# A change to a kernel

A Trainium2 kernel in Tile. Each change is traced through the code before it is run; then its result is given, and at the end why.

## The inputs

The reference program's inputs, by name, type and shape:

~~~text
x: float32 [128, 128, 512]
adj: float32 [128, 128, 128]
L0_gnn_W: float32 [8, 512, 64]
L0_gnn_b: float32 [8, 64]
L0_gnn_a_self: float32 [8, 64]
L0_gnn_a_neigh: float32 [8, 64]
L1_gnn_W1: float32 [1024, 512]
L1_gnn_b1: float32 [1024]
L1_gnn_gamma: float32 [1024]
L1_gnn_beta: float32 [1024]
L1_gnn_W2: float32 [512, 1024]
L1_gnn_b2: float32 [512]
~~~

## The kernel

This version passes the check below. Lines that stand in the diff are not repeated here, as marked.

~~~python
from contextlib import ExitStack
import concourse.bass as bass
import concourse.tile as tile
from concourse import mybir
from concourse.masks import make_identity
from concourse._compat import with_exitstack
F32 = mybir.dt.float32
AF = mybir.ActivationFunctionType
ALU = mybir.AluOpType
AX = mybir.AxisListType
EPS = 1e-5
# ... lines 12 to 17 stand in the diff
    tc: tile.TileContext,
    x: bass.AP,
    adj: bass.AP,
    w0: bass.AP,
    b0: bass.AP,
    a_self: bass.AP,
    a_neigh: bass.AP,
    w1t: bass.AP,
    b1: bass.AP,
    gamma: bass.AP,
    beta: bass.AP,
    w2t: bass.AP,
    b2: bass.AP,
    out: bass.AP,
):
    nc = tc.nc
    G, N, F = x.shape
    P = 128
    DH = w1t.shape[1]
    H = 8
    U = F // H
# ... lines 39 to 65 stand in the diff
        return t
# ... lines 67 to 317 stand in the diff
):
    import numpy as np
    import concourse.bacc as bacc
    from concourse.bass_utils import run_bass_kernel_spmd
    w0 = np.asarray(L0_gnn_W)
    host = {
        "x": x,
        "adj": adj,
        "w0": w0.transpose(1, 0, 2).reshape(w0.shape[1], -1),
        "b0": np.asarray(L0_gnn_b).reshape(-1),
        "a_self": np.asarray(L0_gnn_a_self).reshape(-1),
        "a_neigh": np.asarray(L0_gnn_a_neigh).reshape(-1),
        "w1t": np.asarray(L1_gnn_W1).T,
        "b1": L1_gnn_b1,
        "gamma": L1_gnn_gamma,
        "beta": L1_gnn_beta,
        "w2t": np.asarray(L1_gnn_W2).T,
        "b2": L1_gnn_b2,
    }
    nc = bacc.Bacc("TRN2", target_bir_lowering=False, num_devices=1)
    arrays, args = {}, []
    for name, a in host.items():
        a = np.ascontiguousarray(a)
        arrays[f"in_{name}_dram"] = a
        args.append(
            nc.dram_tensor(
                f"in_{name}_dram", a.shape, mybir.dt.from_np(a.dtype), kind="ExternalInput"
            ).ap()
        )
    shape = tuple(np.shape(x))
    args.append(nc.dram_tensor("out_0_dram", shape, F32, kind="ExternalOutput").ap())
    with tile.TileContext(nc) as tc:
        kernel_body(tc, *args)
    r = run_bass_kernel_spmd(nc, [arrays], core_ids=[0])
    return r.results[0]["out_0_dram"]
~~~

## The check

Each version is built for the chip and then run in the instruction-level simulator with its race detector on. The run must end, and the outputs must be finite and agree with the reference within bounds. A version can fail by a data race, a semaphore race, a deadlock, NaN or inf, wrong values, a read of memory that it has not written, or a refusal by the build. The simulator fills memory that was never written with NaN and refuses most reads of bytes that still belong to an earlier tile. Tile gives a tile its slot at its first write; tiles of one tag take their slots in the order in which the code first writes them, while other ready work may be reordered; a deadlock over slots is found when the kernel is built. The race detector takes semaphore waits and drains, with what follows from them, as order. Queue order serves between TensorE's matmuls and transposes, except in the row-tile case below; on another engine it does not order a compute instruction's write after an earlier compute instruction's read, whatever the distance. It also counts as data races, when nothing orders them, two engines on one PSUM bank and 32-partition quadrant, reads included; two matmuls from different row tiles of one tiling mode into one bank and quadrant; and two Pool instructions in which different Q7 cores both read or both write the same 16 partitions, the cores being counted from each operand's start partition. A wait on an engine's compute instruction covers its earlier compute instructions. Most reads of SBUF or PSUM bytes last written under another tensor's name are refused, padding included.

## Change 1, to the kernel above

~~~diff
--- before.py
+++ after.py
@@ -12,6 +12,13 @@
 SLOPE = 0.2
 BIG = 1e10
 TINY = 1.1754944e-38
+def ACTV(nc, out, in_, func, **kw):
+    if func==AF.Prelu:
+        a=kw.pop('alpha')
+        nc.scalar.activation(out, in_, AF.Identity, **kw)
+        nc.vector.scalar_tensor_tensor(out, out, a, out, op0=ALU.mult, op1=ALU.max)
+    else:
+        nc.scalar.activation(out, in_, func, **kw)
 @with_exitstack
 def kernel_body(
     ctx: ExitStack,
@@ -39,27 +46,38 @@
     KF = F // P
     KH = DH // P
     HALF = 512
-    HH = HALF // N
-    assert N == P and F == HALF and DH == 2 * HALF and H == 2 * HH
-    SROW = 32
-    KE = SROW + H
+    QU = HALF // 2
+    HH = H // 2
+    assert N == P and F == HALF and DH == 2 * HALF and H * N == 2 * HALF and G % 2 == 0
+    PAIRS = G // 2
     const = ctx.enter_context(tc.tile_pool(name="const", bufs=1))
-    work = ctx.enter_context(tc.tile_pool(name="work", bufs=2))
+    work = ctx.enter_context(tc.tile_pool(name="work", bufs=1))
     small = ctx.enter_context(tc.tile_pool(name="small", bufs=4))
+    dram = ctx.enter_context(tc.tile_pool(name="dram", bufs=3, space=bass.MemoryType.DRAM))
     psum = ctx.enter_context(tc.tile_pool(name="psum", bufs=8, space=bass.MemoryType.PSUM))
     def bank(name):
         return psum.tile([P, HALF], F32, tag="bank", name=name)
     st = {}
-    def load(g):
-        s = st[g] = {}
-        s["x"] = work.tile([P, F], F32, tag="x", name=f"x_{g}", bufs=6)
-        s["a"] = work.tile([P, N], F32, tag="a", name=f"a_{g}", bufs=4)
-        nc.sync.dma_start(s["x"], x[g])
-        nc.sync.dma_start(s["a"], adj[g])
-    AHEAD = 3
+    def load(p):
+        s = st[p] = {}
+        gs = slice(2 * p, 2 * p + 2)
+        s["a"] = work.tile([P, 2, N], F32, tag="a", name=f"a_{p}", bufs=2)
+        nc.sync.dma_start(s["a"], adj[gs].rearrange("g n e -> n g e"))
+        s["w"] = work.tile([P, 2, N], F32, tag="w", name=f"w_{p}")
+        for g in range(2):
+            nc.sync.dma_start(s["w"][:, g, :], adj[2 * p + g, 0, :].partition_broadcast(P))
+        s["x"] = work.tile([P, 2, F], F32, tag="x", name=f"x_{p}", bufs=3)
+        nc.sync.dma_start(s["x"], x[gs].rearrange("g n f -> n g f"))
     load(0)
-    w0_sb = const.tile([P, KF, F], F32, name="w0_sb")
-    nc.sync.dma_start(w0_sb, w0.rearrange("(k p) c -> p k c", p=P))
+    def block(dst, ap, i, j, rows, cols):
+        nc.sync.dma_start(
+            dst, ap[i * rows:(i + 1) * rows, j * cols:(j + 1) * cols]
+            .rearrange("(k p) c -> p k c", p=P)
+        )
+    w0_sb = const.tile([P, 7, KF // 2, QU], F32, name="w0_sb")
+    w0_12 = work.tile([P, KF // 2, QU], F32, tag="y2", name="w0_12")
+    for dst, i, j in ((w0_sb[:, 0], 0, 0), (w0_12, 0, 1), (w0_sb[:, 1], 1, 0), (w0_sb[:, 2], 1, 1)):
+        block(dst, w0, i, j, F // 2, QU)
     def spread(ap, n, name):
         t = const.tile([P, n], F32, name=name)
         nc.scalar.dma_start(t, ap.partition_broadcast(P))
@@ -67,251 +85,529 @@
     an_bc = spread(a_neigh, F, "an_bc")
     as_bc = spread(a_self, F, "as_bc")
     b0_bc = spread(b0, F, "b0_bc")
-    load(1)
-    w1_sb = const.tile([P, KF, DH], F32, name="w1_sb")
-    nc.sync.dma_start(w1_sb, w1t.rearrange("(k p) c -> p k c", p=P))
-    b1_bc = spread(b1, DH, "b1_bc")
-    g_bc = spread(gamma, DH, "g_bc")
-    be_bc = spread(beta, DH, "be_bc")
     b2_bc = spread(b2, F, "b2_bc")
-    load(2)
-    w2_sb = const.tile([P, KH, F], F32, name="w2_sb")
-    nc.sync.dma_start(w2_sb, w2t.rearrange("(k p) c -> p k c", p=P))
+    bw_bc = const.tile([P, F], F32, name="bw_bc")
+    b1_sb = const.tile([P, KH], F32, name="b1_sb")
+    gb = const.tile([P, 2, KH], F32, name="gb")
+    for t, ap in ((b1_sb, b1), (gb[:, 0, :], gamma), (gb[:, 1, :], beta)):
+        nc.scalar.dma_start(t, ap.rearrange("(k p) -> p k", p=P))
+    w1_sb = const.tile([P, 7, KF // 2, HALF], F32, name="w1_sb")
+    staged = work.tile([P, 2, DH], F32, tag="h", name="staged")
+    w1_21 = staged[:, 0, :].rearrange("p (k c) -> p k c", k=KF // 2)
+    for dst, i, j in ((w1_sb[:, 0], 0, 0), (w1_21, 0, 1), (w1_sb[:, 1], 1, 0), (w1_sb[:, 2], 1, 1)):
+        block(dst, w1t, i, j, F // 2, HALF)
+    w2_sb = const.tile([P, 7, KH // 2, QU + 1], F32, name="w2_sb")
+    w2_12 = staged[:, 1, :].rearrange("p (k c) -> p k c", k=KH // 2)
+    w2_blocks = ((w2_sb[:, 0, :, :QU], 0, 0), (w2_12, 0, 1), (w2_sb[:, 1, :, :QU], 1, 0),
+                 (w2_sb[:, 2, :, :QU], 1, 1))
+    for dst, i, j in w2_blocks:
+        block(dst, w2t, i, j, DH // 2, QU)
     ident = const.tile([P, P], F32, name="ident")
     make_identity(nc, ident)
-    mhalf = const.tile([P, 1], F32, name="mhalf")
+    mhalf = const.tile([P, 2], F32, name="mhalf")
     nc.gpsimd.memset(mhalf, -0.5)
-    wa = const.tile([P, KF, KE], F32, name="wa")
-    nc.gpsimd.memset(wa, 0.0)
-    for a_bc, c0 in ((an_bc, 0), (as_bc, SROW)):
-        for k in range(KF):
-            prod = work.tile([P, H, U], F32, tag="prod", name=f"prod_{c0}_{k}")
-            nc.vector.tensor_mul(prod.rearrange("p h u -> p (h u)"), w0_sb[:, k, :], a_bc)
-            nc.vector.tensor_reduce(wa[:, k, c0:c0 + H], prod, AX.X, ALU.add)
-    lhs_aug, rhs_aug = [], []
-    for n in range(2):
-        l = const.tile([KE, N], F32, name=f"lhs_aug{n}")
-        nc.gpsimd.memset(l[0:SROW], 1.0)
-        r = const.tile([KE, H, N], F32, name=f"rhs_aug{n}")
-        nc.gpsimd.memset(r[0:SROW], 0.0)
-        nc.gpsimd.tensor_copy(
-            r[SROW:KE], ident[SROW:KE, SROW:KE].unsqueeze(2).to_broadcast([H, H, N])
-        )
-        lhs_aug.append(l)
-        rhs_aug.append(r)
-    def rstd_of(var, name):
-        ve = small.tile([P, 1], F32, tag="ve", name=f"ve_{name}")
-        nc.vector.tensor_scalar(ve, var, EPS, None, op0=ALU.add)
-        rs = small.tile([P, 1], F32, tag="rs", name=f"rs_{name}")
-        nc.gpsimd.tensor_tensor(rs, ve, mhalf, op=ALU.pow)
-        return rs
-    def moments(t, n, name):
-        q = n // HALF
-        stats = small.tile([P, q, 6], F32, tag=f"stats{q}", name=f"stats_{name}")
-        for i in range(q):
-            nc.vector.bn_stats(stats[:, i, :], t[:, i * HALF:(i + 1) * HALF])
-        mv = small.tile([P, 2], F32, tag="mv", name=f"mv_{name}")
-        nc.vector.bn_aggr(mv, stats.rearrange("p q s -> p (q s)"))
-        return mv
-    def s1_transpose(g):
-        s = st[g]
-        pt = bank(f"pt_{g}")
-        for k in range(KF):
-            nc.tensor.transpose(pt[:, k * P:(k + 1) * P], s["x"][:, k * P:(k + 1) * P], ident)
-        pa = bank(f"pa_{g}")
-        nc.tensor.transpose(pa[:, :N], s["a"], ident)
-        xT = s["xT"] = work.tile([P, KF, N], F32, tag="xT", name=f"xT_{g}")
-        nc.scalar.copy(xT.rearrange("p k n -> p (k n)"), pt)
-        hT = s["hT"] = work.tile([P, N], F32, tag="hT", name=f"hT_{g}")
-        deg = small.tile([P, 1], F32, tag="deg", name=f"deg_{g}")
+    mean1 = const.tile([P, 1], F32, name="mean1")
+    nc.gpsimd.memset(mean1, 1.0 / DH)
+    fts = []
+    for i in range(2):
+        t = const.tile([P, 2, H, U + 1], F32, name=f"ft{i}")
+        nc.gpsimd.memset(t[:, :, :, U:], 1.0)
+        fts.append(t)
+    def second_sums(eng, w, b12):
+        b11, b21, b22, t4, t1, t2, t3 = (w[i] for i in range(7))
+        eng.tensor_tensor(t1, b12, b11, op=ALU.subtract)
+        eng.tensor_tensor(t2, b22, t1, op=ALU.subtract)
+        eng.tensor_tensor(t3, b22, b12, op=ALU.subtract)
+        eng.tensor_tensor(t4, b21, t2, op=ALU.subtract)
+    def prepare_first():
+        second_sums(nc.vector, [w0_sb[:, i] for i in range(7)], w0_12)
+    def prepare_hidden():
+        a11, a12, a22, s1, s2, s3, s4 = (w1_sb[:, i] for i in range(7))
+        nc.gpsimd.tensor_tensor(s1, w1_21, a22, op=ALU.add)
+        nc.gpsimd.tensor_tensor(s2, s1, a11, op=ALU.subtract)
+        nc.gpsimd.tensor_tensor(s3, a11, w1_21, op=ALU.subtract)
+        nc.gpsimd.tensor_tensor(s4, a12, s2, op=ALU.subtract)
+    def prepare_output():
+        gbs = const.tile([P, KH, 2], F32, name="gbs")
+        nc.vector.tensor_scalar(gbs[:, :, 0], gb[:, 0, :], 1.0 / DH, None, op0=ALU.mult)
+        nc.vector.tensor_copy(gbs[:, :, 1], gb[:, 1, :])
+        pv = [bank(f"pv{j}") for j in range(2)]
+        for blk, i, j in w2_blocks:
+            for k in range(KH // 2):
+                nc.tensor.matmul(
+                    pv[j][:2, :QU], gbs[:, i * KH // 2 + k, :], blk[:, k, :],
+                    start=(i == 0 and k == 0), stop=(i == 1 and k == KH // 2 - 1),
+                )
+        sums = const.tile([2, F], F32, name="sums")
+        for j in range(2):
+            nc.vector.tensor_copy(sums[:, j * QU:(j + 1) * QU], pv[j][:2, :QU])
+        sums_d = dram.tile([2, F], F32, tag="sums_d", name="sums_d")
+        nc.scalar.dma_start(sums_d, sums)
+        gw = work.tile([P, F], F32, tag="y2", name="gw")
+        for c, t in ((0, gw), (1, bw_bc)):
+            nc.scalar.dma_start(t, sums_d[c].partition_broadcast(P))
+        for blk, i, j in w2_blocks:
+            for k in range(KH // 2):
+                c = i * KH // 2 + k
+                nc.vector.scalar_tensor_tensor(
+                    blk[:, k, :], blk[:, k, :], gb[:, 0, c:c + 1], gw[:, j * QU:(j + 1) * QU],
+                    op0=ALU.mult, op1=ALU.subtract,
+                )
+        second_sums(nc.vector, [w2_sb[:, i, :, :QU] for i in range(7)], w2_12)
+        for i in (0, 1, 5):
+            nc.vector.memset(w2_sb[:, i, :, QU:], 1.0 / DH)
+    steps = []
+    def step(lag, time):
+        def keep(fn):
+            steps.append((time, len(steps), lag, fn))
+            return fn
+        return keep
+    def at(lag, time, fn, *args):
+        step(lag, time)(lambda p, s: fn(p, s, *args))
+    def chain(kind, lag, times, multiply, w, extra=0):
+        tag = f"chain{w}"
+        def product(p, s, i):
+            where, start = {1: ("X", 1), 2: ("Y", 1), 6: ("X", 0), 5: ("W", 1), 7: ("X", 0),
+                            4: ("X", 0), 3: ("W", 0)}[i]
+            if start:
+                s[kind, where] = bank(f"{kind}{where}_{p}")
+            multiply(s, i, s[kind, where], start)
+        def copy(p, s, i):
+            n = w + (extra if i < 2 else 0)
+            t = s[kind, i] = work.tile([P, w + (w == QU)], F32, tag=f"{tag}_{i}", name=f"{kind}{i}_{p}")
+            nc.scalar.copy(t[:, :n], s[kind, "X"][:, :n])
+        for i, t in zip((1, 2, 6, 5, 7, 4, 3), times):
+            at(lag, t, product, i)
+        for i, t in enumerate(times[7:]):
+            at(lag, t, copy, i)
+    @step(0, 33.0)
+    def nodes(p, s):
+        a = s["a"]
+        dd = small.tile([P, 2], F32, tag="dd", name=f"dd_{p}")
+        junk = work.tile([P, N], F32, tag="junk", name=f"junk_{p}")
+        for g in range(2):
+            nc.vector.scalar_tensor_tensor(
+                junk, a[:, g, :], 0.0, s["w"][:, g, :], op0=ALU.not_equal, op1=ALU.mult,
+                accum_out=dd[:, g:g + 1],
+            )
+        dn = small.tile([P, 2], F32, tag="dn", name=f"dn_{p}")
+        nc.vector.tensor_scalar(dn, dd, TINY, None, op0=ALU.max)
+        nc.vector.reciprocal(dn, dn)
+        nc.vector.scalar_tensor_tensor(dn, dd, 0.0, dn, op0=ALU.is_gt, op1=ALU.mult)
+        s["hD"] = work.tile([P, 2, N], F32, tag="hD", name=f"hD_{p}")
+        for g in range(2):
+            nc.vector.tensor_scalar(
+                s["hD"][:, g, :], a[:, g, :], 0.0, dn[:, g:g + 1], op0=ALU.not_equal, op1=ALU.mult
+            )
+    @step(0, 36.0)
+    def mask(p, s):
+        s["neg"] = work.tile([P, 2, N], F32, tag="neg", name=f"neg_{p}", bufs=2)
+        nc.gpsimd.tensor_scalar(s["neg"], s["a"], -1.0, BIG, op0=ALU.add, op1=ALU.mult)
+    @step(1, 1.75)
+    def transposes(p, s):
+        s["pt"] = []
+        for g in range(2):
+            t = bank(f"pt_{p}_{g}")
+            for k in range(KF):
+                nc.tensor.transpose(
+                    t[:, k * P:(k + 1) * P], s["x"][:, g, k * P:(k + 1) * P], ident
+                )
+            s["pt"].append(t)
+        s["pa"] = bank(f"pa_{p}")
+        for i, t in enumerate((s["a"], s["hD"])):
+            for g in range(2):
+                c = (2 * i + g) * N
+                nc.tensor.transpose(s["pa"][:, c:c + N], t[:, g, :], ident)
+    def x_evict(p, s, g):
+        if g == 0:
+            s["xT"] = work.tile([P, 2, KF, N], F32, tag="xT", name=f"xT_{p}")
+        nc.scalar.copy(s["xT"][:, g].rearrange("p k n -> p (k n)"), s["pt"][g])
+    at(1, 2.6, x_evict, 0)
+    at(1, 3.2, x_evict, 1)
+    @step(1, 3.8)
+    def d_evict(p, s):
+        s["hDT"] = work.tile([P, 2, N], F32, tag="hDT", name=f"hDT_{p}")
+        nc.scalar.copy(s["hDT"].rearrange("p g n -> p (g n)"), s["pa"][:, 2 * N:])
+    @step(1, 3.3)
+    def edges(p, s):
+        deg = small.tile([P, 2], F32, tag="deg", name=f"deg_{p}")
+        hT = work.tile([P, 2, N], F32, tag="hT", name=f"hT_{p}")
+        for g in range(2):
+            nc.vector.tensor_scalar(
+                hT[:, g, :], s["pa"][:, g * N:(g + 1) * N], 0.0, None, op0=ALU.not_equal,
+                op1=ALU.add, accum_out=deg[:, g:g + 1],
+            )
+        nc.vector.tensor_scalar(deg, deg, 1.0, None, op0=ALU.max)
+        nc.vector.reciprocal(deg, deg)
+        s["hB"] = work.tile([P, 2, N], F32, tag="hB", name=f"hB_{p}")
+        for g in range(2):
+            nc.vector.tensor_scalar(
+                s["hB"][:, g, :], hT[:, g, :], deg[:, g:g + 1], None, op0=ALU.mult
+            )
+    @step(1, 24.94)
+    def propagator(p, s):
+        s["pd"] = bank(f"pd_{p}")
+        for g in range(2):
+            nc.tensor.matmul(
+                s["pd"][:, g * N:(g + 1) * N], s["hB"][:, g, :], s["hDT"][:, g, :],
+                start=True, stop=True,
+            )
+    @step(1, 25.8)
+    def r_evict(p, s):
+        s["R"] = work.tile([P, 2, N], F32, tag="R", name=f"R_{p}", bufs=3)
+        nc.scalar.copy(s["R"].rearrange("p g n -> p (g n)"), s["pd"][:, :2 * N])
+    def first_sums(s, key, name, a, i, engine, tag):
+        if i == 0:
+            shape = list(a[0][0].shape)
+            s[key] = work.tile([P, 4] + shape[1:], F32, tag=tag, name=name)
+        t = s[key]
+        in0, in1, op = (
+            (a[1][0], a[1][1], ALU.add), (t[:, 0], a[0][0], ALU.subtract),
+            (a[0][0], a[1][0], ALU.subtract), (a[0][1], t[:, 1], ALU.subtract),
+        )[i]
+        engine.tensor_tensor(t[:, i], in0, in1, op=op)
+    def halves(t, n):
+        return [[t[:, g, :n], t[:, g, n:]] for g in range(2)]
+    def x_sums(p, s, i):
+        first_sums(s, "xS", f"xS_{p}", halves(s["xT"], KF // 2), i, nc.gpsimd, "xS")
+    for i in range(4):
+        at(1, 10.4 + 0.65 * i, x_sums, i)
+    def rows_product(s, i, a, sums, w, n, nk, extra, to, start):
+        lhs = {1: a[0][0], 2: a[0][1], 3: sums[:, 3], 4: a[1][1], 5: sums[:, 0], 6: sums[:, 1],
+               7: sums[:, 2]}[i]
+        rhs = w[:, {1: 0, 2: 1, 3: 2, 4: 3, 5: 4, 6: 5, 7: 6}[i]]
+        n += extra if i in (1, 2, 6) else 0
+        for k in range(nk):
+            nc.tensor.matmul(
+                to[:, :n], lhs[:, k, :], rhs[:, k, :n], start=bool(start) and k == 0,
+                stop=(k == nk - 1), skip_group_check=True,
+            )
+    def feature(s, i, to, start):
+        rows_product(s, i, halves(s["xT"], KF // 2), s["xS"], w0_sb, QU, KF // 2, 0, to, start)
+    chain("pf", 1, (17.06, 17.94, 18.81, 19.69, 20.56, 23.19, 24.06, 18.0, 19.75, 21.55),
+          feature, QU)
+    def by_head(t):
+        return t[:, :QU].rearrange("p (h u) -> p h u", h=HH)
+    def f_sum(p, s, g, j, i, where):
+        ft = s["ft"] = fts[p % 2]
+        dst = ft[:, g, j * HH:(j + 1) * HH, :U]
+        if i is None:
+            nc.scalar.copy(dst, by_head(s["pf", where]))
+        else:
+            nc.vector.tensor_tensor(dst, by_head(s["pf", i]), by_head(s["pf", where]), op=ALU.add)
+    at(1, 18.95, f_sum, 0, 0, 0, "Y")
+    at(1, 22.1, f_sum, 1, 1, 2, "W")
+    at(1, 25.0, f_sum, 0, 1, 1, "W")
+    at(1, 25.4, f_sum, 1, 0, None, "X")
+    def product(p, s, g, c):
+        if (g, c) == (0, 0):
+            s["sc"] = small.tile([P, 2, 2, H], F32, tag="sc", name=f"sc_{p}")
+        t = s["prod", g, c] = work.tile([P, H, U], F32, tag="prod", name=f"prod_{p}_{g}{c}", bufs=2)
+        nc.gpsimd.tensor_tensor(
+            t, s["ft"][:, g, :, :U], (an_bc, as_bc)[c].rearrange("p (h u) -> p h u", h=H),
+            op=ALU.mult,
+        )
+    def score(p, s, g, c):
+        nc.vector.tensor_reduce(s["sc"][:, c, g, :], s["prod", g, c], AX.X, ALU.add)
+    at(1, 25.5, product, 0, 0)
+    at(1, 26.8, product, 1, 0)
+    at(1, 28.0, product, 0, 1)
+    at(1, 29.3, product, 1, 1)
+    at(1, 27.0, score, 0, 0)
+    at(1, 28.3, score, 1, 0)
+    at(1, 31.0, score, 0, 1)
+    at(1, 31.8, score, 1, 1)
+    @step(1, 32.35)
+    def transpose_scores(p, s):
+        s["pr"] = bank(f"pr_{p}")
+        nc.tensor.transpose(
+            s["pr"][:2 * H, :N], s["sc"][:, 0].rearrange("p g h -> p (g h)"), ident
+        )
+    @step(1, 32.6)
+    def spread_rows(p, s):
+        rows = work.tile([2 * H, N], F32, tag="rows", name=f"rows_{p}")
+        nc.vector.tensor_copy(rows, s["pr"][:2 * H, :N])
+        rd = dram.tile([2, H, N], F32, tag="rd", name=f"rd_{p}")
+        nc.sync.dma_start(rd.rearrange("g h n -> (g h) n"), rows)
+        s["nb"] = work.tile([P, 2, H, N], F32, tag="nb", name=f"nb_{p}")
+        for g in range(2):
+            nc.sync.dma_start(
+                s["nb"][:, g].rearrange("p h n -> p (h n)"),
+                rd[g].rearrange("h n -> (h n)").partition_broadcast(P),
+            )
+    def masked(p, s, g, q):
+        t = s["nb"][:, g, q * HH:(q + 1) * HH, :]
+        nc.gpsimd.tensor_tensor(
+            t, t, s["neg"][:, g, None, :].to_broadcast([P, HH, N]), op=ALU.add
+        )
+    def leaky(p, s, g, q):
+        for h in range(q * HH, (q + 1) * HH):
+            t = s["nb"][:, g, h, :]
+            ACTV(nc, t, t, AF.Prelu, bias=s["sc"][:, 1, g, h:h + 1], alpha=SLOPE)
+    def largest(p, s, g, q):
+        if (g, q) == (0, 0):
+            s["nm"] = small.tile([P, 2, H], F32, tag="nm", name=f"nm_{p}")
+        hs = slice(q * HH, (q + 1) * HH)
+        nc.vector.tensor_reduce(
+            s["nm"][:, g, hs], s["nb"][:, g, hs, :], AX.X, ALU.max, negate=True
+        )
+    def exponential(p, s, g, q):
+        for h in range(q * HH, (q + 1) * HH):
+            t = s["nb"][:, g, h, :]
+            ACTV(nc, t, t, AF.Exp, bias=s["nm"][:, g, h:h + 1])
+    for (g, q), tm, tl, tx, te in (
+        ((0, 0), 0.0, 3.9, 5.5, 12.5), ((0, 1), 1.3, 5.8, 7.6, 13.8),
+        ((1, 0), 3.9, 7.2, 10.5, 15.1), ((1, 1), 5.2, 9.2, 11.5, 16.4),
+    ):
+        at(2, tm, masked, g, q)
+        at(2, tl, leaky, g, q)
+        at(2, tx, largest, g, q)
+        at(2, te, exponential, g, q)
+    @step(2, 21.44)
+    def e_transpose(p, s):
+        for g in range(2):
+            for q in range(2):
+                t = s["pet", g, q] = bank(f"pet_{p}_{g}{q}")
+                for h in range(HH):
+                    nc.tensor.transpose(
+                        t[:, h * N:(h + 1) * N], s["nb"][:, g, q * HH + h, :], ident
+                    )
+    def e_evict(p, s, g, q):
+        if (g, q) == (0, 0):
+            s["eT"] = work.tile([P, 2, H, N], F32, tag="eT", name=f"eT_{p}")
+        copy = (nc.scalar.copy, nc.vector.tensor_copy)[q]
+        copy(
+            s["eT"][:, g, q * HH:(q + 1) * HH, :].rearrange("p h n -> p (h n)"), s["pet", g, q]
+        )
+    at(2, 22.3, e_evict, 0, 0)
+    at(2, 22.6, e_evict, 0, 1)
+    at(2, 23.3, e_evict, 1, 0)
+    at(2, 23.4, e_evict, 1, 1)
+    def attend(p, s, g):
+        for q in range(2):
+            t = s["pav", g, q] = bank(f"pav_{p}_{g}{q}")
+            for h in range(HH):
+                nc.tensor.matmul(
+                    t[:, h * (U + 1):(h + 1) * (U + 1)], s["eT"][:, g, q * HH + h, :],
+                    s["ft"][:, g, q * HH + h, :], start=True, stop=True,
+                )
+    at(2, 25.4, attend, 0)
+    at(2, 27.1, attend, 1)
+    def attended(p, s, g):
+        if g == 0:
+            s["y"] = work.tile([P, 2, F], F32, tag="y", name=f"y_{p}")
+        rden = small.tile([P, 2, HH], F32, tag="rden", name=f"rden_{p}_{g}")
+        for q in range(2):
+            t = s["pav", g, q][:, :HH * (U + 1)].rearrange("p (h u) -> p h u", h=HH)
+            nc.vector.reciprocal(rden[:, q, :], t[:, :, U])
+            nc.vector.tensor_tensor(
+                s["y"][:, g, q * QU:(q + 1) * QU].rearrange("p (h u) -> p h u", h=HH),
+                t[:, :, :U], rden[:, q, :].unsqueeze(2).to_broadcast([P, HH, U]), op=ALU.mult,
+            )
+    at(2, 27.7, attended, 0)
+    at(2, 29.1, attended, 1)
+    def add_bias(p, s, g):
+        nc.gpsimd.tensor_tensor(s["y"][:, g, :], s["y"][:, g, :], b0_bc, op=ALU.add)
+    at(2, 30.5, add_bias, 0)
+    at(2, 31.8, add_bias, 1)
+    def residual(p, s, g):
+        y = s["y"][:, g, :]
+        nc.vector.scalar_tensor_tensor(y, y, 0.0, s["x"][:, g, :], op0=ALU.max, op1=ALU.add)
+        moments(p, s, "a", y, g)
+    def moments(p, s, key, t, g):
+        if g == 0:
+            s["mv", key] = small.tile([P, 2, 2], F32, tag="mv", name=f"mv{key}_{p}")
+        stats = small.tile([P, 6], F32, tag="stats", name=f"stats{key}_{p}_{g}")
+        nc.vector.bn_stats(stats, t)
+        nc.vector.bn_aggr(s["mv", key][:, g, :], stats)
+        if g == 1:
+            ve = small.tile([P, 2], F32, tag="ve", name=f"ve{key}_{p}")
+            nc.vector.tensor_scalar(ve, s["mv", key][:, :, 1], EPS, None, op0=ALU.add)
+            s["rs", key] = small.tile([P, 2], F32, tag="rs", name=f"rs{key}_{p}")
+            nc.gpsimd.tensor_tensor(s["rs", key], ve, mhalf, op=ALU.pow)
+    def normalize(s, key, t, g):
         nc.vector.tensor_scalar(
-            hT, pa[:, :N], 0.0, None, op0=ALU.not_equal, op1=ALU.add, accum_out=deg
-        )
-        ew = s["ew"] = small.tile([P, 1], F32, tag="ew", name=f"ew_{g}")
-        nc.vector.tensor_copy(ew, pa[:, 0:1])
-        nc.vector.tensor_scalar(deg, deg, 1.0, None, op0=ALU.max)
-        be = small.tile([P, 1], F32, tag="be", name=f"be_{g}")
-        nc.vector.reciprocal(be, deg)
-        hb = s["hb"] = work.tile([P, N], F32, tag="hb", name=f"hb_{g}")
-        nc.scalar.activation(hb, hT, AF.Copy, scale=be)
-        neg = s["neg"] = work.tile([P, N], F32, tag="neg", name=f"neg_{g}")
-        nc.gpsimd.tensor_scalar(neg, s["a"], -1.0, BIG, op0=ALU.add, op1=ALU.mult)
-    def s2_features(g):
-        s = st[g]
-        l, r = lhs_aug[g % 2], rhs_aug[g % 2]
-        pe = bank(f"pe_{g}")
+            t, t, s["mv", key][:, g, 0:1], s["rs", key][:, g:g + 1], op0=ALU.subtract,
+            op1=ALU.mult,
+        )
+    at(2, 32.9, residual, 0)
+    at(2, 34.3, residual, 1)
+    @step(2, 37.0)
+    def first_output(p, s):
+        for g in range(2):
+            normalize(s, "a", s["y"][:, g, :], g)
+    def skip(p, s, g):
+        if g == 0:
+            s["o"] = work.tile([P, 2, F], F32, tag="o", name=f"o_{p}", bufs=2)
+        nc.vector.scalar_tensor_tensor(
+            s["o"][:, g, :], s["y"][:, g, :], 2.0, b2_bc, op0=ALU.mult, op1=ALU.add
+        )
+    at(3, 9.0, skip, 0)
+    at(3, 9.8, skip, 1)
+    def propagate(p, s, g):
+        t = s["pz", g] = bank(f"pz_{p}_{g}")
         for k in range(KF):
             nc.tensor.matmul(
-                pe[:KE, :N], wa[:, k, :], s["xT"][:, k, :], start=(k == 0), stop=(k == KF - 1)
-            )
-        nc.scalar.copy(l[SROW:KE], pe[SROW:KE, :N])
-        nc.vector.tensor_mul(
-            r[0:H],
-            pe[0:H, None, :N].to_broadcast([H, H, N]),
-            ident[0:H, 0:H].unsqueeze(2).to_broadcast([H, H, N]),
-        )
-        pd = bank(f"pd_{g}")
-        nc.tensor.matmul(pd[:, :N], s["hT"], s["hb"], start=True, stop=True)
-        nc.tensor.matmul(pd[:, N:N + 1], s["hT"], s["ew"], start=True, stop=True)
-        sm = s["S"] = work.tile([P, N], F32, tag="S", name=f"S_{g}", bufs=4)
-        nc.scalar.copy(sm, pd[:, :N])
-        dn = small.tile([P, 1], F32, tag="dn", name=f"dn_{g}")
-        nc.vector.tensor_scalar(dn, pd[:, N:N + 1], TINY, None, op0=ALU.max)
-        nc.vector.reciprocal(dn, dn)
-        dd = s["D"] = small.tile([P, 1], F32, tag="D", name=f"D_{g}")
+                t[:, k * N:(k + 1) * N], s["y"][:, g, k * P:(k + 1) * P], s["R"][:, g, :],
+                start=True, stop=True,
+            )
+    at(3, 0.0, propagate, 0)
+    at(3, 0.9, propagate, 1)
+    def z_evict(p, s, g):
+        if g == 0:
+            s["zT"] = work.tile([P, 2, KF, N], F32, tag="zT", name=f"zT_{p}")
+        nc.scalar.copy(s["zT"][:, g].rearrange("p k n -> p (k n)"), s["pz", g])
+    at(3, 1.1, z_evict, 0)
+    at(3, 1.95, z_evict, 1)
+    def z_sums(p, s, i):
+        if i == 0:
+            s["zS"] = work.tile([P, 4, KF // 2, N], F32, tag="zS", name=f"zS_{p}")
+        b, t = halves(s["zT"], KF // 2), s["zS"]
+        in0, in1 = ((b[1][0], b[0][0]), (b[1][1], t[:, 0]), (b[1][1], b[1][0]),
+                    (b[0][1], t[:, 1]))[i]
+        nc.gpsimd.tensor_tensor(t[:, i], in0, in1, op=ALU.subtract)
+    for i, t in enumerate((2.6, 3.25, 6.5, 8.0)):
+        at(3, t, z_sums, i)
+    def hidden(s, i, to, start):
+        w = w1_sb[:, {1: 0, 2: 1, 3: 6, 4: 2, 5: 3, 6: 4, 7: 5}[i]]
+        b, t = halves(s["zT"], KF // 2), s["zS"]
+        rhs = {1: b[0][0], 2: b[0][1], 3: b[1][1], 4: t[:, 3], 5: t[:, 0], 6: t[:, 1],
+               7: t[:, 2]}[i]
+        for m in range(KH // 2):
+            for k in range(KF // 2):
+                nc.tensor.matmul(
+                    to[:, m * N:(m + 1) * N], w[:, k, m * P:(m + 1) * P], rhs[:, k, :],
+                    start=bool(start) and m == 0 and k == 0, stop=(k == KF // 2 - 1),
+                    skip_group_check=True,
+                )
+    chain("ph", 3, (3.06, 4.81, 6.56, 8.31, 10.06, 13.56, 15.31, 5.0, 8.5, 11.85), hidden,
+          HALF)
+    def hid(s, g, q):
+        return s["h"][:, g, q * KH // 2:(q + 1) * KH // 2, :]
+    def h_sum(p, s, g, q, i, where):
+        if where == "Y":
+            s["h"] = work.tile([P, 2, KH, N], F32, tag="h", name=f"h_{p}")
+        nc.vector.tensor_tensor(
+            hid(s, g, q).rearrange("p k n -> p (k n)"), s["ph", i], s["ph", where], op=ALU.add
+        )
+    at(3, 6.8, h_sum, 0, 0, 0, "Y")
+    at(3, 12.6, h_sum, 1, 1, 2, "W")
+    at(3, 17.3, h_sum, 1, 0, 1, "W")
+    def relu(p, s, g, q):
+        dst = hid(s, g, q)
+        src = dst
+        if (g, q) == (0, 1):
+            src = s["ph", "X"].rearrange("p (k n) -> p k n", n=N)
+        for k in range(KH // 2):
+            c = q * KH // 2 + k
+            ACTV(nc, dst[:, k, :], src[:, k, :], AF.Relu, bias=b1_sb[:, c:c + 1])
+    at(3, 18.4, relu, 1, 1)
+    at(3, 20.2, relu, 0, 1)
+    at(3, 24.0, relu, 1, 0)
+    at(3, 26.2, relu, 0, 0)
+    def square(p, s, g, q):
+        if (g, q) == (0, 0):
+            s["sq"] = work.tile([P, 2, KH, N], F32, tag="sq", name=f"sq_{p}")
+        ACTV(nc,
+            s["sq"][:, g, q * KH // 2:(q + 1) * KH // 2, :], hid(s, g, q), AF.Square
+        )
+    for i, (g, q) in enumerate(((0, 0), (0, 1), (1, 0), (1, 1))):
+        at(3, 27.5 + 0.6 * i, square, g, q)
+    def squares(p, s, g):
+        if g == 0:
+            s["ss"] = work.tile([P, 2, N], F32, tag="ss", name=f"ss_{p}")
+        nc.vector.tensor_reduce(
+            s["ss"][:, g, :], s["sq"][:, g].rearrange("p k n -> p n k"), AX.X, ALU.add
+        )
+    at(3, 35.6, squares, 0)
+    at(3, 35.7, squares, 1)
+    def h_sums(p, s, i):
+        first_sums(s, "hS", f"hS_{p}", halves(s["h"], KH // 2), i,
+                   nc.vector if i < 2 else nc.gpsimd, "hS")
+    at(3, 25.5, h_sums, 0)
+    at(3, 30.1, h_sums, 1)
+    at(3, 33.0, h_sums, 2)
+    at(3, 34.3, h_sums, 3)
+    def weigh(s, i, to, start):
+        rows_product(s, i, halves(s["h"], KH // 2), s["hS"], w2_sb, QU, KH // 2, 1, to, start)
+    chain("py", 3, (28.9, 30.63, 32.4, 34.1, 35.9, 38.2, 39.95, 30.7, 34.2, 37.7), weigh,
+          QU, 1)
+    def y_sum(p, s, g, j, i, where):
+        n = QU
+        if where == "Y":
+            s["y2"] = work.tile([P, 2, 2, QU + 1], F32, tag="y2", name=f"y2_{p}")
+            n += 1
+        dst = s["y2"][:, g, j, :n]
+        if i is None:
+            nc.scalar.copy(dst, s["py", where][:, :n])
+        else:
+            nc.vector.tensor_tensor(dst, s["py", i][:, :n], s["py", where][:, :n], op=ALU.add)
+    at(3, 32.55, y_sum, 0, 0, 0, "Y")
+    at(3, 38.2, y_sum, 1, 1, 2, "W")
+    at(4, 0.1, y_sum, 0, 1, 1, "W")
+    at(3, 40.0, y_sum, 1, 0, None, "X")
+    @step(3, 37.65)
+    def sum_squares(p, s):
+        s["pm"] = bank(f"pm_{p}")
+        for g in range(2):
+            nc.tensor.matmul(
+                s["pm"][:, g:g + 1], s["ss"][:, g, :], mean1, start=True, stop=True
+            )
+    @step(3, 38.7)
+    def h_rstd(p, s):
+        m2 = small.tile([P, 2], F32, tag="m2", name=f"m2_{p}")
+        for g, m in enumerate((s["y2"][:, 0, 0, QU:], s["py", 1][:, QU:])):
+            nc.vector.tensor_tensor(m2[:, g:g + 1], m, m, op=ALU.mult)
+        ve = small.tile([P, 2], F32, tag="ve", name=f"veh_{p}")
+        nc.vector.tensor_tensor(ve, s["pm"][:, :2], m2, op=ALU.subtract)
+        nc.vector.tensor_scalar(ve, ve, 0.0, EPS, op0=ALU.max, op1=ALU.add)
+        s["rs", "h"] = small.tile([P, 2], F32, tag="rs", name=f"rsh_{p}")
+        nc.gpsimd.tensor_tensor(s["rs", "h"], ve, mhalf, op=ALU.pow)
+    def y_scale(p, s, g):
+        t = s["y2"][:, g, :, :QU]
         nc.vector.scalar_tensor_tensor(
-            dd, pd[:, N:N + 1], 0.0, dn, op0=ALU.is_gt, op1=ALU.mult
-        )
-        pf = bank(f"pf_{g}")
-        for k in range(KF):
-            nc.tensor.matmul(
-                pf, s["xT"][:, k, :], w0_sb[:, k, :], start=(k == 0), stop=(k == KF - 1)
-            )
-        ft = s["ft"] = work.tile([P, F], F32, tag="ft", name=f"ft_{g}", bufs=3)
-        nc.scalar.copy(ft, pf)
-    def s3_softmax(g):
-        s = st[g]
-        l, r = lhs_aug[g % 2], rhs_aug[g % 2]
-        d = work.tile([P, H, N], F32, tag="d", name=f"d_{g}")
-        ps = []
-        for q in range(2):
-            p = bank(f"ps_{g}_{q}")
-            nc.tensor.matmul(
-                p, l, r[:, q * HH:(q + 1) * HH, :].rearrange("r h n -> r (h n)"),
-                start=True, stop=True,
-            )
-            ps.append(p)
-        for q in range(2):
-            dq = d[:, q * HH:(q + 1) * HH, :].rearrange("p h n -> p (h n)")
-            nc.scalar.activation(dq, ps[q], AF.Copy, scale=SLOPE)
-            nc.vector.tensor_max(dq, ps[q], dq)
-            nc.gpsimd.tensor_tensor(
-                d[:, q * HH:(q + 1) * HH, :], d[:, q * HH:(q + 1) * HH, :],
-                s["neg"][:, None, :].to_broadcast([P, HH, N]), op=ALU.add,
-            )
-        nmax = small.tile([P, H], F32, tag="nmax", name=f"nmax_{g}")
-        for q in range(2):
-            nc.vector.tensor_reduce(
-                nmax[:, q * HH:(q + 1) * HH], d[:, q * HH:(q + 1) * HH, :], AX.X, ALU.max,
-                negate=True,
-            )
-        den = small.tile([P, H], F32, tag="den", name=f"den_{g}")
-        e = s["e"] = work.tile([P, H, N], F32, tag="e", name=f"e_{g}")
-        for h in range(H):
-            nc.scalar.activation(
-                e[:, h, :], d[:, h, :], AF.Exp, bias=nmax[:, h:h + 1], accum_out=den[:, h:h + 1]
-            )
-        rd = s["rden"] = small.tile([P, H], F32, tag="rden", name=f"rden_{g}")
-        nc.vector.reciprocal(rd, den)
-    def s4_transpose(g):
-        s = st[g]
-        eT = s["eT"] = work.tile([P, H, N], F32, tag="eT", name=f"eT_{g}")
-        for q in range(2):
-            p = bank(f"pet_{g}_{q}")
-            for h in range(HH):
-                nc.tensor.transpose(p[:, h * N:(h + 1) * N], s["e"][:, q * HH + h, :], ident)
-            dst = eT[:, q * HH:(q + 1) * HH, :].rearrange("p h n -> p (h n)")
-            if q:
-                nc.vector.tensor_copy(dst, p)
-            else:
-                nc.scalar.copy(dst, p)
-    def s5_attend(g):
-        s = st[g]
-        p = bank(f"pav_{g}")
-        for h in range(H):
-            nc.tensor.matmul(
-                p[:, h * U:(h + 1) * U], s["eT"][:, h, :], s["ft"][:, h * U:(h + 1) * U],
-                start=True, stop=True,
-            )
-        y = work.tile([P, F], F32, tag="y", name=f"y_{g}")
-        nc.vector.tensor_mul(
-            y.rearrange("p (h u) -> p h u", h=H),
-            p.rearrange("p (h u) -> p h u", h=H),
-            s["rden"].unsqueeze(2).to_broadcast([P, H, U]),
-        )
-        nc.gpsimd.tensor_tensor(y, y, b0_bc, op=ALU.add)
-        nc.vector.scalar_tensor_tensor(y, y, 0.0, s["x"], op0=ALU.max, op1=ALU.add)
-        mv = moments(y, F, f"a{g}")
-        rs = rstd_of(mv[:, 1:2], f"a{g}")
-        x1 = s["x1"] = work.tile([P, F], F32, tag="x1", name=f"x1_{g}")
-        nc.vector.tensor_scalar(x1, y, mv[:, 0:1], rs, op0=ALU.subtract, op1=ALU.mult)
-        res = s["res"] = work.tile([P, F], F32, tag="res", name=f"res_{g}")
-        nc.vector.scalar_tensor_tensor(res, x1, 2.0, b2_bc, op0=ALU.mult, op1=ALU.add)
-    def s6_propagate(g):
-        s = st[g]
-        p = bank(f"pz_{g}")
-        for k in range(KF):
-            nc.tensor.matmul(
-                p[:, k * N:(k + 1) * N], s["x1"][:, k * P:(k + 1) * P], s["S"],
-                start=True, stop=True,
-            )
-        zT = s["zT"] = work.tile([P, KF, N], F32, tag="zT", name=f"zT_{g}")
-        nc.scalar.copy(zT.rearrange("p k n -> p (k n)"), p)
-    def s7_hidden(g):
-        s = st[g]
-        h = s["h"] = work.tile([P, DH], F32, tag="h", name=f"h_{g}")
-        for q in range(2):
-            cols = slice(q * HALF, (q + 1) * HALF)
-            p = bank(f"ph_{g}_{q}")
-            for k in range(KF):
-                nc.tensor.matmul(
-                    p, s["zT"][:, k, :], w1_sb[:, k, cols], start=(k == 0), stop=(k == KF - 1)
-                )
-            nc.vector.scalar_tensor_tensor(
-                h[:, cols], p, s["D"], b1_bc[:, cols], op0=ALU.mult, op1=ALU.add
-            )
-            nc.scalar.activation(h[:, cols], h[:, cols], AF.Relu)
-        mv = moments(h, DH, f"h{g}")
-        rs = rstd_of(mv[:, 1:2], f"h{g}")
-        for q in range(2):
-            cols = slice(q * HALF, (q + 1) * HALF)
-            nc.vector.scalar_tensor_tensor(
-                h[:, cols], h[:, cols], mv[:, 0:1], g_bc[:, cols],
-                op0=ALU.subtract, op1=ALU.mult,
-            )
-            nc.vector.scalar_tensor_tensor(
-                h[:, cols], h[:, cols], rs, be_bc[:, cols], op0=ALU.mult, op1=ALU.add
-            )
-    def s8_propagate(g):
-        s = st[g]
-        uT = s["uT"] = work.tile([P, KH, N], F32, tag="uT", name=f"uT_{g}")
-        per = HALF // N
-        for q in range(2):
-            p = bank(f"pu_{g}_{q}")
-            for k in range(per):
-                c = q * per + k
-                nc.tensor.matmul(
-                    p[:, k * N:(k + 1) * N], s["h"][:, c * P:(c + 1) * P], s["S"],
-                    start=True, stop=True,
-                )
-            dst = uT[:, q * per:(q + 1) * per, :].rearrange("p k n -> p (k n)")
-            if q:
-                nc.vector.tensor_copy(dst, p)
-            else:
-                nc.scalar.copy(dst, p)
-    def s9_output(g):
-        s = st.pop(g)
-        p = bank(f"py_{g}")
-        for k in range(KH):
-            nc.tensor.matmul(
-                p, s["uT"][:, k, :], w2_sb[:, k, :], start=(k == 0), stop=(k == KH - 1)
-            )
-        o = work.tile([P, F], F32, tag="o", name=f"o_{g}", bufs=3)
-        nc.vector.scalar_tensor_tensor(o, p, s["D"], s["res"], op0=ALU.mult, op1=ALU.add)
-        mv = moments(o, F, f"o{g}")
-        rs = rstd_of(mv[:, 1:2], f"o{g}")
-        nc.vector.tensor_scalar(o, o, mv[:, 0:1], rs, op0=ALU.subtract, op1=ALU.mult)
-        nc.sync.dma_start(out[g], o)
-    order = (
-        (s6_propagate, 2), (s4_transpose, 1), (s1_transpose, 0), (s7_hidden, 2),
-        (s2_features, 0), (s3_softmax, 0), (s8_propagate, 2), (s5_attend, 1), (s9_output, 2),
-    )
-    for t in range(G + 2):
-        if AHEAD <= t + AHEAD - 1 < G:
-            load(t + AHEAD - 1)
-        for stage, lag in order:
-            if 0 <= t - lag < G:
-                stage(t - lag)
+            t, t, s["rs", "h"][:, g:g + 1], bw_bc.rearrange("p (j c) -> p j c", j=2),
+            op0=ALU.mult, op1=ALU.add,
+        )
+    at(4, 0.6, y_scale, 1)
+    at(4, 1.3, y_scale, 0)
+    def output(p, s, g):
+        s["pq", g] = bank(f"pq_{p}_{g}")
+        nc.tensor.matmul(
+            s["pq", g], s["R"][:, g, :], s["y2"][:, g, :, :QU], start=True, stop=True
+        )
+    at(4, 11.81, output, 0)
+    at(4, 12.7, output, 1)
+    def o_sum(p, s, g):
+        t = s["o"][:, g, :]
+        nc.vector.tensor_tensor(t, t, s["pq", g], op=ALU.add)
+    def o_stats(p, s, g):
+        moments(p, s, "o", s["o"][:, g, :], g)
+    at(4, 13.4, o_sum, 0)
+    at(4, 14.1, o_sum, 1)
+    at(4, 14.8, o_stats, 0)
+    at(4, 15.6, o_stats, 1)
+    @step(4, 19.6)
+    def o_norm(p, s):
+        for g in range(2):
+            normalize(s, "o", s["o"][:, g, :], g)
+        nc.sync.dma_start(
+            out[2 * p:2 * p + 2].rearrange("g n f -> n g f"), s["o"]
+        )
+    steps.sort(key=lambda e: e[:2])
+    last = max(lag for _, _, lag, _ in steps)
+    with tc.manual_schedule():
+        prepare_first()
+        for t in range(PAIRS + last):
+            if 0 < t < PAIRS:
+                load(t)
+            for _, _, lag, fn in steps:
+                if 0 <= t - lag < PAIRS:
+                    fn(t - lag, st[t - lag])
+            if t == 1:
+                prepare_hidden()
+                prepare_output()
+            st.pop(t - last, None)
 def kernel(
     x, adj, L0_gnn_W, L0_gnn_b, L0_gnn_a_self, L0_gnn_a_neigh,
     L1_gnn_W1, L1_gnn_b1, L1_gnn_gamma, L1_gnn_beta, L1_gnn_W2, L1_gnn_b2,
~~~

### Trace

1. Hunks.
- Hunk 1 adds `ACTV`: Prelu becomes ScalarE Identity plus a VectorE `max(a*t, t)`.
- Hunk 2: graphs go in pairs; `work` drops to `bufs=1`; a DRAM pool appears; tags a, w, x; `w0_sb` holds 7 blocks, `w0_12` borrows tag y2.
- Hunk 3: blocked `w1_sb`, `w2_sb`; `staged` borrows tag h; three seven-product chains in PSUM banks X, Y, W; attention through DRAM tile `rd`; the layer norm folded into `w2_sb`; steps sorted by time under `tc.manual_schedule()`, lags 0 to 4.

2. Does SBUF fit? P=N=128, F=512, DH=1024, KF=4, KH=8, QU=256, U=64. Bytes per partition, each tile rounded to 32:
- const: w0 14336, five broadcasts 10240, b1_sb 32, gb 64, w1 28672, w2 28800, ident 512, mhalf and mean1 64, fts 8320, gbs 64, sums 2048 = 93152.
- work: a 2048, w 1024, x 12288, y2 4128, h 8192, junk 512, hD 1024, neg 2048, xT 4096, hDT/hT/hB 3072, R 3072, xS 4096, chain256 3168, chain512 6144, prod 4096, rows 512, nb 8192, eT 8192, y 4096, o 8192, zT 4096, zS 4096, sq 8192, ss 1024, hS 8192 = 113792.
- small: (9×32+128+64)×4 = 1920.
Total 208864. The Trainium skill, SBUF — State Buffer, gives about 208 KiB usable; about 4,000 bytes remain.

3. Can an SBUF slot be asked for before its holder's last read? Pair p runs lag L in trip p+L.
- a (2): last read lag 1; pair p+2 loads in trip p+2.
- x (3): last read lag 2, 34.3.
- neg (2): last read lag 2 at 5.2; pair p+2 writes at 36.0 of that trip.
- R (3): last read lag 4 at 12.7; pair p+3 writes at 25.8 of that trip.
- nb: read to 21.44, rewritten 32.6. y: read to 9.8, rewritten 27.7. o (2): lag 3 at 9.0 to lag 4 at 19.6.
- y2: `w0_12` ends in `prepare_first`, `gw` in trip 1; `y2_p` is read to 12.7, the next written at 32.55.
- h: `staged` ends in trip 1, `h_0` starts in trip 3; reads end at 38.2.
- chain256_1: pf 19.75 to 25.0, py 34.2 to 0.1 of the next trip. prod (2): writes 25.5, 26.8, read 27.0, write 28.0, read 28.3, write 29.3.
Every request follows the holder's last read in program order.

4. Do more than 8 banks live? Middle trip: pyW to 0.1; pz 0.0–1.95; pt0, pt1, pa 1.75–3.8 (4 live with pz1, then with phX); phX 3.06–20.2, phW 8.31–17.3, pq 11.81–14.1 (4); pfX 17.06–25.4, pfW 19.69–25.0, four pet 21.44–23.4 (6); pav four at 27.1 (4); pyX, W, pm at 37.65 (3). The peak is 6. First and last trips hold subsets, plus two `pv` in trip 1.

5. Is the seven-product algebra right? Order for pf: M1→X 17.06, M2→Y, copy0 18.0, M6→X 18.81, M5→W, copy1 19.75 (M1+M6), M7→X 20.56, copy2 21.55, M4→X 23.19, M3→W 24.06. C11=copy0+Y. C22=copy2+W at 22.1, before M3 lands. C12=copy1+W at 25.0. C21=X, and `t4, b21, t2, op=ALU.subtract` carries the minus sign. The slots `b11, b21, b22, t4, t1, t2, t3` match `rhs` indices 0..6. In `hidden`, A12 is w1t block (1,0), `w1_sb[:, 1]`; B12 is `b[1][0]`; C21 (hidden half 1, graph 0) is `relu` (0,1) from X. Sums precede use: zS1 3.25 < 6.56, zS2 6.5 < 10.06, zS3 8.0 < 13.56; hS0 at 25.5 follows the relus at 18.4 and 24.0; hS1 30.1 < 32.4, hS3 34.3 < 39.95. All four blocks come out correctly.

6. Do the written-bits hold? The Trainium skill, PSUM — Partial Sum Buffer, says a first matmul clears the bits of the whole bank and a later one overwrites where they are clear. `start=bool(start) and m == 0 and k == 0` clears once; m=1..3 at k=0 overwrite, and later products add. X, Y and W are separate tiles. pd, pav, pz and pm use `start=True, stop=True` and never accumulate.

7. Are unwritten bytes read? Column 256 of `w2_sb` is set by `for i in (0, 1, 5)` and read only for `i in (1, 2, 6)`, which map to slots 0, 1, 5. Copies 0 and 1 of py take 257 columns of X, all written by M1. Graph 0's mean is M1+M2 in that column; graph 1's is copy1, A11+S2 = A21+A22. Only `y2[:, 0, 0, QU:]` is read past QU, written at 32.55. pf copies write and read `:QU`. Column U of `fts` is memset before `attend`. `bw_bc` is written in trip 1 and first read in trip 4. `rd` and `sums_d` are written whole before being broadcast. No read lacks a writer of its name.

8. Does the rest of the mathematics match? R[m,n] = Σe hB[e,m]·hDT[e,n] = S[m,n]·D[n]; as `rhs` in `propagate` and `lhsT` in `output` it scales node n by D. `w` is `adj[g, 0, :]`, the old `ew`. With gw = Σγ·W2/DH, h·(γW2−gw)·rs + βW2 equals LN(h)·W2. The mask now precedes the leaky step: −1e10 becomes −2e9, still 0 after Exp; a fully masked row stays uniform up to rounding, and the row maximum gives a denominator of at least 1. The variance is clamped by `0.0, EPS, op0=ALU.max`. One line is undecided: `accum_out=dd` with `op1=ALU.mult` must sum, and the Trainium skill does not say which reduction it uses.

9. Are operands legal? GpSimd touches, among others, xT, xS, zT, zS, h, hS, nb, ft, y, ve, w1_sb: all SBUF, all from partition 0, so core counts agree. Each VectorE sum has at most one PSUM input. Matmul widths are 1, 65, 128, 256, 257 and 512; four 65-column heads fill 260 columns. The DMAs with `"(k p) -> p k"` have a strided last dim; the Trainium skill, DMA: Bandwidth & Descriptors, says this lowers to one descriptor per element, here 1024 over 16 engines, far below its limit of 65,535.

10. Are there unordered accesses? The kernel writes no semaphore; Tile derives waits from tile accesses. `pa` is read by VectorE at 3.3 and ScalarE at 3.8 within one tile, which Tile serialises by bank. X is copied by ScalarE between matmuls: the copy depends on the earlier product, and the next product writes bytes the copy read. All contractions use 128 rows, so no second row tile exists. The VectorE op in `ACTV` reads what ScalarE just wrote in `nb`, a tracked dependency that points forward. What `manual_schedule` does internally is not printed.

11. No fault follows from the printed lines. The open points are possible only: the strided vector DMAs at build, the reduction behind `dd`, and ordering under `manual_schedule`. The riskiest new access is the read of column 256 through `rhs[:, k, :n]`, closed by `nc.vector.memset(w2_sb[:, i, :, QU:], 1.0 / DH)` for slots 0, 1, 5. The version should pass.

Verdict before the run: it passes the check (chance of passing: 75 in 100).

### Result

The version passed the check.

## Why change 1 passed

A near version read memory that it had not written, or went out of bounds:

~~~text
RuntimeError: Attempt to read data for psum tensor pfX_0_180 (id: 4) accessed memory that's partially uninitialized
~~~

From that version to this one:

~~~diff
--- before.py
+++ after.py
@@ -165,7 +165,6 @@
     def at(lag, time, fn, *args):
         step(lag, time)(lambda p, s: fn(p, s, *args))
-    def chain(kind, lag, times, side, multiply, widths):
-        w, w1 = widths
-        tag = f"chain{w1}"
+    def chain(kind, lag, times, multiply, w, extra=0):
+        tag = f"chain{w}"
         def product(p, s, i):
             where, start = {1: ("X", 1), 2: ("Y", 1), 6: ("X", 0), 5: ("W", 1), 7: ("X", 0),
@@ -175,6 +174,6 @@
             multiply(s, i, s[kind, where], start)
         def copy(p, s, i):
-            n = w1 if i < 2 else w
-            t = s[kind, i] = work.tile([P, w1], F32, tag=f"{tag}_{i}", name=f"{kind}{i}_{p}")
+            n = w + (extra if i < 2 else 0)
+            t = s[kind, i] = work.tile([P, w + (w == QU)], F32, tag=f"{tag}_{i}", name=f"{kind}{i}_{p}")
             nc.scalar.copy(t[:, :n], s[kind, "X"][:, :n])
         for i, t in zip((1, 2, 6, 5, 7, 4, 3), times):
@@ -286,6 +285,6 @@
     def feature(s, i, to, start):
         rows_product(s, i, halves(s["xT"], KF // 2), s["xS"], w0_sb, QU, KF // 2, 0, to, start)
-    chain("pf", 1, (17.06, 17.94, 18.81, 19.69, 20.56, 23.19, 24.06, 18.0, 19.75, 21.55), 0,
-          feature, (QU, QU + 1))
+    chain("pf", 1, (17.06, 17.94, 18.81, 19.69, 20.56, 23.19, 24.06, 18.0, 19.75, 21.55),
+          feature, QU)
     def by_head(t):
         return t[:, :QU].rearrange("p (h u) -> p h u", h=HH)
@@ -482,6 +481,6 @@
                     skip_group_check=True,
                 )
-    chain("ph", 3, (3.06, 4.81, 6.56, 8.31, 10.06, 13.56, 15.31, 5.0, 8.5, 11.85), 1, hidden,
-          (HALF, HALF))
+    chain("ph", 3, (3.06, 4.81, 6.56, 8.31, 10.06, 13.56, 15.31, 5.0, 8.5, 11.85), hidden,
+          HALF)
     def hid(s, g, q):
         return s["h"][:, g, q * KH // 2:(q + 1) * KH // 2, :]
@@ -532,6 +531,6 @@
     def weigh(s, i, to, start):
         rows_product(s, i, halves(s["h"], KH // 2), s["hS"], w2_sb, QU, KH // 2, 1, to, start)
-    chain("py", 3, (28.9, 30.63, 32.4, 34.1, 35.9, 38.2, 39.95, 30.7, 34.2, 37.7), 0, weigh,
-          (QU, QU + 1))
+    chain("py", 3, (28.9, 30.63, 32.4, 34.1, 35.9, 38.2, 39.95, 30.7, 34.2, 37.7), weigh,
+          QU, 1)
     def y_sum(p, s, g, j, i, where):
         n = QU
~~~

The narrowest place is the extra column 256, which carries the mean of the hidden layer through the py chain and does not exist in the pf chain. Both chains share the tags `chain256_0..2`, whose tiles are `w + (w == QU)` = 257 wide.

The matmul width is set in `rows_product` by `n += extra if i in (1, 2, 6) else 0`. `feature` passes 0, so `pfX` receives 256 columns; `weigh` passes 1, so M1 and M6 write 257 columns of `pyX`. The evacuation must match, and `n = w + (extra if i < 2 else 0)` does so: the pf call ends `feature, QU)` with `extra=0`, and the py call ends `QU, 1)`.

The near version had `n = w1 if i < 2 else w` with `feature, (QU, QU + 1))`. Its pf copies 0 and 1 read 257 columns of a bank in which the matmuls wrote 256. The message names that tensor, `pfX_0_180`, as "partially uninitialized"; the reader is likely copy 0 at 18.0, just after M1 at 17.06.

The message refuses a read of uninitialized memory, and the check adds that most reads of bytes last written under another tensor's name are refused too. `by_head` keeps only `:QU`, so the stray column would not have reached an output; on a chip this was not run.

The trace in hindsight. Step 7 decided it: "pf copies write and read `:QU`", while py copies 0 and 1 take 257 columns written by M1. Step 11 ranked the read of column 256 of `w2_sb` riskiest; the near version broke at the pf copy.

Step 4 has one false count: "4 live with pz1, then with phX". `pt0` is copied out at 2.6, so at 3.06 three banks live: pt1, pa, phX. The peak of 6 stands, and step 2's 208864 bytes recount correctly.

The pass settles, for the build and simulator, the strided `"(k p) -> p k"` DMAs, the sum behind `accum_out=dd`, and ordering under `manual_schedule`. Step 10 rested on the unprinted body of `manual_schedule`.

To carry over. When one helper serves several matmul chains and only one of them carries an extra column, compare for each caller the width of every PSUM copy with the width its matmuls write. The width of the shared destination tile is not the width to copy.
